# A change to a kernel

A Trainium2 kernel in Tile. Each change is traced through the code before it is run; then its result is given, and at the end why.

## The inputs

From the reference program:

~~~python
kernel_name = 'mk_decoder_preln_d2_seqx_r4_07c152'
~~~

The reference program's inputs, by name, type and shape:

~~~text
x: float32 [8, 512, 256]
ctx_1024: float32 [8, 512, 256]
mask_Bx1xSxS2_ik1: int32 [8, 1, 512, 512]
mask_BxS2_bk0: bool [8, 512]
L0_attn_Wq: float32 [256, 256]
L0_attn_Wk: float32 [256, 256]
L0_attn_Wv: float32 [256, 256]
L0_attn_gamma: float32 [1]
L0_xattn_adj: float32 [512, 512]
L0_xattn_Wq: float32 [256, 256]
L0_xattn_bq: float32 [256]
L0_xattn_Wk: float32 [256, 256]
L0_xattn_bk: float32 [256]
L0_xattn_Wv: float32 [256, 256]
L0_xattn_bv: float32 [256]
L0_xattn_Wo: float32 [256, 256]
L0_xattn_bo: float32 [256]
L0_ffn_wqkv: float32 [2, 256, 1536]
L0_ffn_q_scale: float32 [2, 64]
L0_ffn_k_scale: float32 [2, 64]
L0_ffn_wo: float32 [2, 512, 256]
L0_ffn_ln_g: float32 [2, 256]
L0_ffn_ln_b: float32 [2, 256]
L0_ffn_w1: float32 [2, 256, 1364]
L0_ffn_b1: float32 [2, 1364]
L0_ffn_w2: float32 [2, 682, 256]
L0_ffn_b2: float32 [2, 256]
L1_attn_wq: float32 [256, 256]
L1_attn_bq: float32 [256]
L1_attn_wk: float32 [256, 256]
L1_attn_bk: float32 [256]
L1_attn_wv: float32 [256, 256]
L1_attn_bv: float32 [256]
L1_attn_wo: float32 [256, 256]
L1_attn_bo: float32 [256]
L1_xattn_ln_gamma: float32 [256]
L1_xattn_ln_beta: float32 [256]
L1_xattn_Wq: float32 [256, 512]
L1_xattn_Wkv: float32 [256, 1024]
L1_xattn_Wout: float32 [512, 256]
L1_ffn_router_w: float32 [256, 8]
L1_ffn_w1: float32 [8, 256, 1024]
L1_ffn_w2: float32 [8, 1024, 256]
~~~

## The kernel

This version passes the check below. Parts that the changes do not touch are left out, as marked.

~~~python
import heapq
import itertools
from contextlib import ExitStack, contextmanager, nullcontext
import numpy as np
import concourse.bass as bass
import concourse.tile as tile
from concourse import bass_isa, mybir
from concourse.masks import make_identity
F32 = mybir.dt.float32
F32R = mybir.dt.float32r
BF16 = mybir.dt.bfloat16
I32 = mybir.dt.int32
# ... lines 13 to 19 left out
P = 128
B, S, C = 8, 512, 256
NST = S // P
NT = B * NST
# ... lines 24 to 31 left out
NEXP, CAP, FF = 8, 512, 1024
SUM_MIN, SUM_MAX = 1e-15, 1e15
WSLOT = 4352
class Decoder:
    def __init__(self, ctx, tc, t):
# ... lines 37 to 46 left out
        self.ident = self.alloc(self.const, [P, P], F32, "ident")
        make_identity(nc, self.ident)
# ... lines 49 to 55 left out
    def alloc(self, pool, shape, dtype, tag, bufs=None):
        self.n_names += 1
        return pool.tile(shape, dtype, tag=tag, name=f"{tag}_{self.n_names}", bufs=bufs)
# ... lines 59 to 73 left out
        rows, n = src.shape
# ... lines 75 to 78 left out
    def transpose4(self, srcs, tag="tr"):
        ps = self.bank(tag)
        for i, src in enumerate(srcs):
            self.nc.tensor.transpose(ps[:, i * P : (i + 1) * P], src, self.ident)
        return ps
    def rsqrt(self, pool, out, v, tag):
# ... lines 85 to 88 left out
        nc.vector.reciprocal(out, t)
# ... lines 90 to 118 left out
    def transposed_rows(self, pool, rows, tag, bufs=2):
# ... lines 120 to 174 left out
    def heads_out(self, pool, po, sums, n_heads, d, tag):
        nc = self.nc
        n = n_heads * d
        inv = self.alloc(pool, [P, n_heads], F32, tag + "_inv", bufs=2)
        nc.vector.reciprocal(inv, sums)
        o = self.alloc(pool, [P, n], F32, tag + "_o", bufs=2)
        nc.vector.tensor_tensor(
            o.rearrange("p (h d) -> p h d", d=d),
            po[:, :n].rearrange("p (h d) -> p h d", d=d),
            inv.unsqueeze(2).broadcast_to([P, n_heads, d]),
            ALU.mult,
        )
        ps = self.transpose4([o[:, i * P : (i + 1) * P] for i in range(n // P)], "pj")
        oT = self.alloc(pool, [P, n // P, P], F32, tag + "_oT", bufs=2)
        self.evac(oT.rearrange("p a b -> p (a b)"), ps[:, :n])
        return oT
# ... lines 191 to 194 left out
    def stage_self_attention(self, w):
        nc = self.nc
        wq, wk, wv = w
        with self.tc.tile_pool(name="sa", bufs=2) as pool:
            gamma = self.alloc(pool, [P, 1], F32, "gamma", bufs=1)
            nc.sync.dma_start(gamma, self.t["a_gamma"].broadcast_to([P, 1]))
# ... lines 201 to 227 left out
    def self_item(self, pool, b, i, fT, gT, h, xn, gamma):
# ... lines 229 to 239 left out
        def after():
            scale = self.alloc(pool, [P, 1], F32, "sa_scale", bufs=2)
            nc.vector.reciprocal(scale, total)
# ... lines 243 to 316 left out
    def cross_items(self, pool, b, i, qT, kT, v, bias, wo, bo):
# ... lines 318 to 336 left out
        def after():
            oT = self.heads_out(pool, po[0], sums, 16, 16, "xa")
            ps = self.bank("pj")
            nc.tensor.matmul(ps[:, :C], self.ones[:1, :], bo, start=True, stop=False)
            for k in range(2):
                nc.tensor.matmul(ps[:, :C], oT[:, k, :], wo[:, k, :], start=False, stop=(k == 1))
# ... lines 343 to 372 left out
    def local_attention(self, l, y, w):
        nc, t = self.nc, self.t
        wqkv, wo = w
        with self.tc.tile_pool(name="la", bufs=1) as pool:
# ... lines 377 to 389 left out
            for j, n in ((0, "c_qs"), (1, "c_ks")):
                nc.sync.dma_start(scale[:, j, :], t[n][l : l + 1, :].broadcast_to([P, 64]))
# ... lines 392 to 396 left out
            for b in range(B):
# ... lines 398 to 427 left out
                for i in range(NST):
                    q3 = qk[:, i, :].rearrange("p (h d) -> p h d", d=64)
                    nc.vector.tensor_tensor(
                        q3, q3, rn[:, i * 16 : (i + 1) * 16].unsqueeze(2).broadcast_to([P, 16, 64]), ALU.mult
# ... lines 432 to 437 left out
                    cos = tab["cos"][:, i].unsqueeze(2).broadcast_to([P, 2, 8, 64])
                    sin = tab["sin"][:, i].unsqueeze(2).broadcast_to([P, 2, 8, 64])
# ... lines 440 to 450 left out
    def local_items(self, pool, b, i, qkT, v, mask, y, wo):
# ... lines 452 to 472 left out
        def after():
            oT = self.heads_out(pool, po[0], sums, 8, 64, "la")
            ps = self.bank("pj")
            for k in range(4):
                nc.tensor.matmul(ps[:, :C], oT[:, k, :], wo[:, k, :], start=(k == 0), stop=(k == 3))
# ... lines 478 to 584 left out
    def scaled(self, pool, a, c, tag):
# ... lines 586 to 589 left out
        nc.vector.reciprocal(r, s)
        return s, r
    def stage_quantized_attention(self, w):
        nc, t = self.nc, self.t
        with self.tc.tile_pool(name="qa", bufs=1) as pool:
# ... lines 595 to 603 left out
            with self.tc.tile_pool(name="qa1", bufs=2) as tmp:
# ... lines 605 to 610 left out
                for j in range(4):
                    ps_s = self.bank("pj")
                    wi = self.alloc(tmp, [P, 2, C], F32, "qa_wi")
                    for o in range(2):
                        col = slice(2 * j + o, 2 * j + o + 1)
                        diag = self.alloc(tmp, [P, P], F32, "qa_diag")
                        nc.vector.tensor_scalar(diag, self.ident, ws[:, col], None, ALU.mult)
# ... lines 618 to 675 left out
            with self.tc.tile_pool(name="qa2", bufs=2) as tmp:
                for st in range(NST):
                    for tt in range(B):
                        prod = self.alloc(tmp, [P, B, C], F32, "qa_prod")
                        eng = nc.gpsimd if tt % 2 else nc.vector
                        eng.tensor_tensor(
                            prod, k_by_st[:, st],
                            q[:, tt * NST + st, :].unsqueeze(1).broadcast_to([P, B, C]), ALU.mult,
# ... lines 684 to 688 left out
            with self.tc.tile_pool(name="qa3", bufs=1) as tmp:
# ... lines 690 to 692 left out
                nc.vector.reciprocal(pr, ptop)
# ... lines 694 to 698 left out
            with self.tc.tile_pool(name="qa4", bufs=2) as tmp:
                for st in range(NST):
                    for tt in range(B):
                        prod = self.alloc(tmp, [P, B, 16, 16], F32, "qa_prod")
                        eng = nc.gpsimd if tt % 2 else nc.vector
                        eng.tensor_tensor(
                            prod, v_by_st[:, st].rearrange("p s (h d) -> p s h d", d=16),
                            aw[:, st, tt].rearrange("p h s -> p s h").unsqueeze(3).broadcast_to([P, B, 16, 16]),
# ... lines 707 to 711 left out
            with self.tc.tile_pool(name="qa5", bufs=2) as tmp:
# ... lines 713 to 718 left out
                nc.vector.reciprocal(mr, mtop)
# ... lines 720 to 740 left out
    def bias_rows(self, pool, wsc, xs, bias, n):
# ... lines 742 to 745 left out
        nc.vector.reciprocal(brow, bsc[:1, :])
# ... lines 747 to 750 left out
        ps = self.transpose4([xi[:, :P], xi[:, P:]])
# ... lines 752 to 754 left out
    def integer_softmax(self, pool, aw, qs):
# ... lines 756 to 763 left out
        inv = one("is_inv")
        nc.vector.reciprocal(inv, top)
        nc.vector.tensor_scalar(inv, inv, 127.0, None, ALU.mult)
# ... lines 767 to 770 left out
        for st in range(NST):
# ... lines 772 to 775 left out
            rows_bc = rows.unsqueeze(2).broadcast_to([P, n, B])
# ... lines 777 to 779 left out
            nc.vector.tensor_scalar(x, x, inv, MAGIC, ALU.mult, ALU.add)
# ... lines 781 to 803 left out
    def exponential_constants(self, one, top, qs):
# ... lines 805 to 809 left out
        nc.vector.reciprocal(rs, s)
        nc.vector.tensor_tensor(s2, s, s, ALU.mult)
        nc.vector.reciprocal(rs2, s2)
# ... lines 813 to 825 left out
        nc.vector.reciprocal(ix0, x0)
        nc.vector.tensor_scalar(half, ix0, -0.5, -0.5, ALU.mult, ALU.add)
        k16 = one("is_k16")
        nc.vector.reciprocal(k16, ci)
        nc.vector.tensor_scalar(k16, k16, 32767.0 / 2.0**30, None, ALU.mult)
        return dict(floor_x=floor_x, neg_x0=neg_x0, ix0=ix0, half=half, k16=k16, b=bi, c=ci)
    def share_factors(self, pool, rows):
# ... lines 833 to 836 left out
        nc.vector.reciprocal(rows, rows)
# ... lines 838 to 850 left out
    def stage_media_attention(self, w, out):
        nc, t = self.nc, self.t
        wq, wkv, wo = w
        with self.tc.tile_pool(name="ma", bufs=2) as pool:
# ... lines 855 to 861 left out
            for b in range(B):
# ... lines 863 to 867 left out
                nc.sync.dma_start(keys, t["e_mask"][b : b + 1, :].broadcast_to([P, S]))
# ... lines 869 to 905 left out
    def media_items(self, pool, b, i, qT, kT, v, bias, wo):
# ... lines 907 to 925 left out
        def after():
            oT = self.heads_out(pool, po[0], sums, 8, 64, "ma")
            ps = self.bank("pj")
            for k in range(4):
                nc.tensor.matmul(ps[:, :C], oT[:, k, :], wo[:, k, :], start=(k == 0), stop=(k == 3))
# ... lines 931 to 969 left out
    def route(self, pool, slot_in, slot_out, weight):
# ... lines 971 to 996 left out
        top_bc = top.unsqueeze(2).broadcast_to([P, NT, NEXP])
# ... lines 998 to 1001 left out
        nc.vector.reciprocal(gate, gate)
# ... lines 1003 to 1010 left out
        nc.vector.tensor_tensor(hot, e8, which.unsqueeze(2).broadcast_to([P, NT, NEXP]), ALU.is_equal)
# ... lines 1012 to 1061 left out
        rows = self.alloc(pool, [P, NST, C], F32, "ex_rows")
# ... lines 1063 to 1086 left out
class FastDecoder(Decoder):
# ... lines 1088 to 1094 left out
    def __init__(self, ctx, tc, t):
        super().__init__(ctx, tc, t)
        self.sums = self.alloc(self.dram, [self.N_SUMS, 4, S], F32, "sums")
        self.invs = self.alloc(self.dram, [self.N_SUMS, 4, S], F32, "invs")
        self.n_sums = 0
# ... lines 1100 to 1107 left out
    def stage_self_attention(self, w, ahead):
# ... lines 1109 to 1114 left out
        ) as psum:
            gamma = self.alloc(pool, [P, 1], F32, "gamma", bufs=1)
            nc.sync.dma_start(gamma, self.t["a_gamma"].broadcast_to([P, 1]))
            shift = self.alloc(pool, [P, 1], F32, "sa_shift", bufs=1)
            nc.vector.memset(shift, -self.SHIFT)
            inv = self.alloc(pool, [P, NT], F32, "sa_inv", bufs=1)
# ... lines 1121 to 1145 left out
            def turn(b):
                d = held[b]
                d["xnT"] = self.alloc(pool, [P, 2, S], F32, "sa_xnT")
                for c in range(2):
                    ps = bank("pj")
                    for i in range(NST):
                        nc.tensor.transpose(
                            ps[:, i * P : (i + 1) * P], d["xn"][:, i, c * P : (c + 1) * P], self.ident
# ... lines 1154 to 1186 left out
            def weigh(b):
                d = held[b]
                for j in range(NST):
# ... lines 1190 to 1197 left out
                    nc.vector.reciprocal(inv[:, at : at + 1], ps[:, C : C + 1])
                    nc.vector.tensor_tensor(scale, inv[:, at : at + 1], gamma, ALU.mult)
# ... lines 1200 to 1229 left out
            nc.vector.tensor_scalar(ok, inv, 1.0 / self.SHIFTED_MAX, 1.0 / self.SHIFTED_MIN, ALU.max, ALU.min)
            nc.vector.tensor_tensor(ok, ok, inv, ALU.is_equal)
# ... lines 1232 to 1235 left out
        for tag, shape, bufs in tiles:
# ... lines 1237 to 1288 left out
    def stage_cross_attention(self, ahead):
# ... lines 1290 to 1293 left out
        later = Background()
# ... lines 1295 to 1321 left out
        for e in range(2):
            nc.vector.tensor_tensor(
                qb[:, 2 * e : 2 * e + 2], bq, qsc[:, e : e + 1].broadcast_to([P, 2]), ALU.mult
# ... lines 1325 to 1327 left out
        ps = self.pj()
# ... lines 1329 to 1331 left out
        ps = self.pj()
# ... lines 1333 to 1339 left out
        def prepare(b):
            d = held[b] = {"v": v_pad[b % 2]}
            own = (first, second)[b % 2]
            def load():
# ... lines 1344 to 1349 left out
                nc.sync.dma_start(
                    self.slots[b * CAP : (b + 1) * CAP, :].rearrange("(p r) c -> p r c", p=P),
                    empty.unsqueeze(1).broadcast_to([P, CAP // P, self.WIDE]),
# ... lines 1353 to 1364 left out
            def behind():
                nc.gpsimd.tensor_tensor(x, x, bias.unsqueeze(1).broadcast_to([P, NST, C]), ALU.add)
# ... lines 1367 to 1371 left out
            def turn(c):
                ps = self.pj()
                for i in range(NST):
                    nc.tensor.transpose(
                        ps[:, i * P : (i + 1) * P], d["xn"][:, i, c * P : (c + 1) * P], self.ident
# ... lines 1377 to 1420 left out
            yield [Q[1]]
            yield [V[3], M[2]]
            yield []
            yield [M[3]]
        second = None
        for group in prepare(0):
            for thunk in group:
                thunk()
            yield
        yield Ahead.MAIN
        with self.tc.tile_pool(reuse_waits="tile", name="xa", bufs=2) as pool, self.tc.tile_pool(
            reuse_waits="tile", name="xps", bufs=1, space=PSUM
        ) as psum:
            second = pool
            self.pj = lambda: self.alloc(psum, [P, 512], F32, "pj")
            self.reserve(psum, ("pj", [P, 512], 1), ("po", [P, 512], 1), ("sc", [P, 2, 512], 3))
            v_pad.append(padded(1, pool))
            marks = []
            def paced(thunk):
                with self.tc.issue_after(marks[-2]):
                    thunk()
            def scores(n):
                b, rest = divmod(n, 16)
                G, kt = divmod(rest, 4)
                g, e = divmod(G, 2)
                d = held[b]
                d.setdefault("e", {})[rest] = pair = []
                for p in range(2):
                    pair.append(self.alloc(psum, [P, 2, 512], F32, "sc", bufs=3))
                for m in self.together(4):
                    r = (m + 2) % 4
                    rows = slice(32 * r, 32 * r + 32)
                    nc.tensor.matmul(
                        pair[r // 2][:, r % 2, :], d["k"][rows, g, kt * P : (kt + 1) * P], d["q"][rows, e, g, :],
                        start=True, stop=True,
                    )
            def soften(n):
                b, rest = divmod(n, 16)
                kt = rest % 4
                d = held[b]
                for p in range(2):
                    ex = self.alloc(pool, [P, 2, 512], F32, "x_e", bufs=6)
                    nc.scalar.activation(ex, d["e"][rest][p], AF.Exp)
                    nc.vector.tensor_tensor(
                        ex, ex, d["share"][:, kt, :].unsqueeze(1).broadcast_to([P, 2, 512]), ALU.mult
                    )
                    d["e"][rest][p] = ex
                marks.append(self.newest(mybir.EngineType.DVE))
            def weigh(n):
                b, rest = divmod(n, 16)
                G, kt = divmod(rest, 4)
                g, e = divmod(G, 2)
                d = held[b]
                if kt == 0:
                    d["po"] = self.alloc(psum, [P, 512], F32, "po")
                ex = d["e"].pop(rest)
                for m in self.together(4):
                    r = (m + 2) % 4
                    nc.tensor.matmul(
                        d["po"][32 * r : 32 * r + 32, :], d["v"][:, kt, 8 * g + 2 * r + e, :],
                        ex[r // 2][:, r % 2, :], start=(kt == 0), stop=(kt == 3),
                    )
                if kt == 3:
                    o = self.alloc(pool, [P, S], F32, "x_o", bufs=3)
                    nc.scalar.copy(o, d["po"])
                    if e == 0:
                        d["oT", g] = self.alloc(pool, [P, S], F32, "x_oT", bufs=5)
# ... lines 1488 to 1495 stand in the diff
                            for i in range(NST):
                                later.add(3 + i, lambda i=i: project_out(b, i))
                    def divide(rows):
                        for r in range(4):
                            nc.sync.dma_start(wide[at[r], :], rows[r : r + 1, :].broadcast_to([16, S]))
                        if e == 1:
                            later.add(2, multiply)
                    self.inverted(pool, o[0:P:32, :], later, divide)
            def project_out(b, i):
                ps = self.pj()
                for g in range(2):
                    nc.tensor.matmul(
                        ps[:, :C], held[b]["oT", g][:, i * P : (i + 1) * P], wo[:, g, :],
                        start=(g == 0), stop=(g == 1),
                    )
                x = self.x[:, b * NST + i, :]
                nc.vector.tensor_tensor(x, x, ps[:, :C], ALU.add)
                if i == 0:
                    rows = self.x[:, b * NST : (b + 1) * NST, :]
                    held[b]["norm"] = self.ln_pieces(pool, rows, lambda i: rows[:, i, :], "lt_ln")
                means, roots, normals = held[b]["norm"]
                means[i]()
                if i == NST - 1:
                    nc.sync.dma_start(self.away[b], self.x[:, b * NST : (b + 1) * NST, :])
                    for k, root in enumerate(roots):
                        later.add(1 + k, lambda root=root: paced(root))
                    for k, normal in enumerate(normals):
                        later.add(5 + k // 2, lambda normal=normal: paced(normal))
            turns = iter(range(10**6))
            def at_end():
                if next(turns) % 4 == 0:
                    return self.alloc(psum, [P, 512], F32, "pj")
                return self.alloc(psum, [P, 2, 512], F32, "sc", bufs=3)[:, 0, :]
            n = 16 * B
            ready = None
            for i in range(n + 2):
                if i < n:
                    if i % 16 == 0:
                        ready = prepare(i // 16 + 1) if i // 16 + 1 < B else iter(())
                    scores(i)
                    soften(i)
                if i >= 2:
                    weigh(i - 2)
                for thunk in next(ready, ()):
                    if len(marks) > 1:
                        paced(thunk)
                    else:
                        thunk()
                later.tick(2)
                if i == 1:
                    ahead.step()
                if i == n - 14:
                    early.close()
                if i >= n - 13:
                    paced(lambda: ahead.step(2))
                if i == n - 1:
                    self.pj = at_end
            ahead.step(100)
            later.drain()
    def residual(self, pool, b):
        x = self.alloc(pool, [P, NST, C], F32, "lf_x")
        self.nc.sync.dma_start(x, self.away[b])
        return x
    def local_attention(self, l, y, ahead):
        nc, t = self.nc, self.t
        wqkv, wo = self.load_local_attention(l)
        yield
        later = Background()
# ... lines 1564 to 1571 left out
        for j, n in ((0, "c_qs"), (1, "c_ks")):
            nc.sync.dma_start(scale[:, j, :], t[n][l : l + 1, :].broadcast_to([P, 64]))
# ... lines 1574 to 1579 left out
        def turn(b, k):
# ... lines 1581 to 1587 left out
            for i in range(NST):
                nc.tensor.transpose(
                    ps[:, i * P : (i + 1) * P], y[:, b * NST + i, k * P : (k + 1) * P], self.ident
# ... lines 1591 to 1627 left out
        def rotate(b, i, pieces=(0, 1, 2)):
# ... lines 1629 to 1632 left out
            cos = tab["cos"][:, i].unsqueeze(2).broadcast_to([P, 2, 8, 64])
            sin = tab["sin"][:, i].unsqueeze(2).broadcast_to([P, 2, 8, 64])
            if 0 in pieces:
                nc.vector.tensor_tensor(
                    q3, q3, rn.unsqueeze(2).broadcast_to([P, 16, 64]), ALU.mult
# ... lines 1638 to 1646 left out
        def turn_heads(b, i):
            d = held[b]
            for j in range(2):
                ps = self.pj()
                for c in range(4):
                    at = (4 * j + c) * P
                    nc.tensor.transpose(
                        ps[:, c * P : (c + 1) * P], d["rows", i][:, at : at + P], self.ident
# ... lines 1655 to 1682 left out
                [one((p, 2, 2), (r, 3)), one((t, 2))],
                [one((p, 3, 2)), one((t, 3))],
            ]
        second = None
        yield
        for thunks in prepare(0):
            for thunk in thunks:
                thunk()
                yield
        yield Ahead.MAIN
        with self.tc.tile_pool(
            reuse_waits="tile", name="la", bufs=2, side=sides[1]
        ) as pool, self.tc.tile_pool(reuse_waits="tile", name="lps", bufs=1, space=PSUM) as psum:
            second = pool
            self.pj = lambda: self.alloc(psum, [P, 512], F32, "pj", bufs=2)
            one, two = [P, 512], [P, 2, 512]
            if l:
                self.reserve(psum, ("sc", two, 2), ("pj", one, 2), ("po", one, 1), ("sum", one, 1))
            else:
                self.reserve(psum, ("sum", one, 1), ("po", one, 1), ("sc", two, 2), ("pj", one, 2))
            mask = self.alloc(pool, [P, NST, P], F32, "la_mask", bufs=1)
            nc.gpsimd.memset(mask, 1.0)
            for j in range(NST):
                sign = -1 if j % 2 else 1
                nc.gpsimd.affine_select(
                    out=mask[:, j, :], in_=mask[:, j, :], pattern=[[sign, P]], compare_op=ALU.is_ge,
                    fill=0.0, base=0, channel_multiplier=-sign,
                )
            mask = mask.rearrange("p j k -> p (j k)")
            def scores(n):
                b, c = divmod(n, 4)
                d = held[b]
                both = [self.alloc(psum, [P, 2, 512], F32, "sc", bufs=2) for half in range(2)]
                for m in self.together(8):
                    half, jj, r = m // 4, m // 2 % 2, m % 2
                    j = 2 * half + jj
                    to = min((j + 2) * P, S)
                    rows = slice(64 * r, 64 * r + 64)
                    nc.tensor.matmul(
                        both[half][:, r, jj * 256 : jj * 256 + to - j * P],
                        d["qkT"][rows, 4 + c, j * P : (j + 1) * P], d["qkT"][rows, c, j * P : to],
                        start=True, stop=True,
                    )
                for half, ps in enumerate(both):
                    n_cols = 384 if half else 512
                    ex = self.alloc(pool, [P, 2, 512], F32, "la_e", bufs=6)
                    nc.scalar.activation(ex[:, :, :n_cols], ps[:, :, :n_cols], AF.Exp, scale=-1.0)
                    nc.vector.tensor_tensor(
                        ex[:, :, :n_cols], ex[:, :, :n_cols],
                        mask[:, :n_cols].unsqueeze(1).broadcast_to([P, 2, n_cols]), ALU.mult,
                    )
                    d["e", 2 * c + half] = ex
            def over_keys(out, lhsT, ex, half, jj):
                j = 2 * half + jj
                to = min((j + 2) * P, S)
                nc.tensor.matmul(
                    out[:, j * P : to], lhsT(j), ex[:, jj * 256 : jj * 256 + to - j * P],
                    start=(j == 0), stop=(j == 3), skip_group_check=True,
                )
            def weigh(n):
                b, c = divmod(n, 4)
                d = held[b]
                d["po"] = self.alloc(psum, [P, 512], F32, "po")
                for m in self.together(8):
                    half, jj, r = m // 4, m // 2 % 2, m % 2
                    at = 128 * c + 64 * r
                    over_keys(
# ... lines 1750 to 1756 stand in the diff
                ps = self.alloc(psum, [P, 512], F32, "sum")
                for m in self.together(16):
                    hf, jj, r = m // 8, m // 4 % 2, m % 4
                    over_keys(
                        ps[32 * r : 32 * r + 32, :], lambda j: self.ones[:, :32],
                        d["e", 2 * (c - 1 + r // 2) + hf][:, r % 2, :], hf, jj,
                    )
                total = self.alloc(pool, [P, S], F32, "la_total")
                nc.scalar.copy(total, ps)
                def divide(rows):
                    for j in range(2):
                        oT = d["oT", c - 1 + j] = self.alloc(pool, [P, S], F32, "la_oT", bufs=6)
                        self.times_rows(pool, oT, d["o", c - 1 + j], rows[2 * j : 2 * j + 2, :], later)
                    if c == 3:
                        later.add(2, lambda: due.extend((b, i) for i in range(NST)))
                self.inverted(pool, total[0:P:32, :], later, divide)
            def project_out(b, i, ended=False):
                ps = self.pj() if ended else self.alloc(psum, [P, 512], F32, "sum")
                for c in range(4):
                    nc.tensor.matmul(
                        ps[:, :C], held[b]["oT", c][:, i * P : (i + 1) * P], wo[:, c, :],
                        start=(c == 0), stop=(c == 3),
                    )
                yt = y[:, b * NST + i, :]
                with self.tc.high_priority(self.AT_ONCE):
                    nc.vector.tensor_tensor(yt, yt, ps[:, :C], ALU.add)
            n = 8 * B
            ahead.step()
            due = []
            for pair in range(0, n + 2, 2):
                if pair < n:
                    if pair % 8 == 0:
                        ready = prepare(pair // 8 + 1) if pair // 8 + 1 < B else [()] * 8
                    scores(pair // 2)
                if pair >= 2:
                    weigh(pair // 2 - 1)
                for i in (pair, pair + 1):
                    with self.in_turn():
                        later.tick(1)
                    if i < n:
                        for thunk in ready[i % 8]:
                            with self.in_turn():
                                thunk()
                                later.tick(1)
                    if i == pair and due:
                        with self.in_turn():
                            project_out(*due.pop(0))
                    if i == n - 6:
                        early.close()
                    if i > n - 6:
                        with self.in_turn():
                            ahead.step()
            ahead.step(100)
            later.drain()
            for tile in due:
                project_out(*tile, ended=True)
    def local_ffn(self, l, y, ahead):
        nc, t = self.nc, self.t
        w1, w2 = self.load_local_ffn(l)
        last = l == 1
        yield
        with self.tc.tile_pool(
            name="lf", bufs=2, reuse_waits="tile", side="left" if last else "right"
        ) as pool:
            gb = self.alloc(pool, [P, 4], F32, "lf_gb", bufs=1)
            b1 = self.alloc(pool, [P, 2 * NHC - 1], F32, "lf_b1", bufs=1)
# ... lines 1823 to 1888 left out
            def turned(b):
                d = held[b]
                hnT = d["hnT"] = self.alloc(pool, [P, 2, S], F32, "lf_hnT")
                for c in range(2):
                    ps = self.pj()
                    for i in range(NST):
                        nc.tensor.transpose(
                            ps[:, i * P : (i + 1) * P], d["hn"][:, i, c * P : (c + 1) * P], self.ident
# ... lines 1897 to 1991 left out
    def integer_weights(self, pool, w):
# ... lines 1993 to 1999 left out
        ident = tile_("ident", [P, P], BF16)
        nc.vector.tensor_copy(ident, self.ident)
# ... lines 2002 to 2007 left out
        quads = self.ident.rearrange("p (q e d) -> p e q d", q=4, e=2)
        for e in range(2):
            nc.vector.tensor_reduce(even[:, e : e + 1], quads[:, e], AX.XY, ALU.add)
        at = tile_("at", [P, 4])
        spots = self.ident.rearrange("p (i k t) -> p k i t", i=NST, k=4)
# ... lines 2013 to 2024 left out
        with self.tc.tile_pool(reuse_waits="tile", name="qw0", bufs=2) as tmp:
            bias = self.alloc(tmp, [P, 4 * C], F32, "qw_bias", bufs=1)
            for j, n in enumerate(("d_bq", "d_bk", "d_bv", "d_bo")):
                nc.sync.dma_start(bias[:, j * C : (j + 1) * C], t[n].broadcast_to([P, C]))
            for j in range(4):
                ps_s = self.bank("pj")
                wi = self.alloc(tmp, [P, 2, C], F32, "qw_wi")
                for o in range(2):
                    col = slice(2 * j + o, 2 * j + o + 1)
                    diag = self.alloc(tmp, [P, P], F32, "qw_diag")
                    nc.vector.tensor_scalar(diag, self.ident, ws[:, col], None, ALU.mult)
# ... lines 2036 to 2040 left out
                nc.vector.reciprocal(rb[:, j * C : (j + 1) * C], ps_s[:, :C])
# ... lines 2042 to 2057 left out
    def bias_parts(self, out, rb, inv, tag):
        nc, part = self.nc, self.ident[:, :3]
        n = rb.shape[1]
        with self.tc.tile_pool(reuse_waits="tile", name=tag, bufs=1) as tmp:
# ... lines 2062 to 2064 left out
            nc.vector.tensor_scalar(v, rb, inv, MAGIC, ALU.mult, ALU.add)
# ... lines 2066 to 2076 left out
    def stage_quantized_attention(self, w):
        nc, q = self.nc, self.q
        wT, ident, ones, magic = q["wT"], q["ident"], q["ones"], q["magic"]
        tc = self.tc
        with tc.tile_pool(reuse_waits="tile", name="qa", bufs=1) as pool:
# ... lines 2082 to 2096 left out
            ) as psum:
# ... lines 2098 to 2115 left out
                def rows(i):
                    ps = [self.alloc(psum, [P, B, P], BF16, "tr", bufs=2) for c in range(2)]
                    for half in range(2):
# ... lines 2119 to 2130 left out
                        for c in range(2):
                            for j in range(4):
                                nc.tensor.transpose(
                                    ps[c][:, 4 * half + j], xi[:, j, c * P : (c + 1) * P], ident
# ... lines 2135 to 2192 left out
                def value_rows(i, half):
# ... lines 2194 to 2206 left out
                    nc.vector.tensor_tensor(
                        f, ps.rearrange("p a (b c) -> p (a b) c", c=C),
                        vrow.unsqueeze(1).broadcast_to([P, 4, C]), ALU.mult,
# ... lines 2210 to 2224 left out
            ) as psum:
                low = self.alloc(tmp, [P, 16, 4, B], BF16, "qa_low")
                nc.vector.tensor_scalar(
                    low, q["at"].unsqueeze(1).unsqueeze(3).broadcast_to([P, 16, 4, B]), -1.0, self.LOW,
                    ALU.add, ALU.mult,
                )
                for n in range(8):
                    ps = self.alloc(psum, [P, 4, 512], F32, "sc")
                    for r in range(4):
                        nc.tensor.matmul(
                            ps[:, r], ident, low.rearrange("p a b c -> p (a b c)"),
# ... lines 2236 to 2259 left out
            ) as psum:
# ... lines 2261 to 2273 left out
                nc.vector.reciprocal(pr, ptop)
# ... lines 2275 to 2285 left out
            ) as psum:
# ... lines 2287 to 2294 left out
                def turn(n):
                    a = aw[:, n]
                    nc.vector.tensor_scalar(a, a, pr, MAGIC, ALU.mult, ALU.add)
                    wide = self.alloc(tmp, [P, 16, 4, 4, B], BF16, "qa_wide")
                    for k in range(4):
                        nc.scalar.activation(
                            wide[:, :, :, k, :].rearrange("p a r s -> p r a s"), a, AF.Identity,
# ... lines 2302 to 2304 left out
                    for half in range(2):
                        ps = self.alloc(psum, [P, 8, P], BF16, "tr", bufs=4)
                        for i in range(8):
                            nc.tensor.transpose(
                                ps[:, i], wide[:, 8 * half + i].rearrange("p r k s -> p (r k s)"), ident
# ... lines 2310 to 2344 left out
            nc.vector.reciprocal(mr, mtop)
# ... lines 2346 to 2349 left out
            nc.vector.reciprocal(osc_inv, osc)
# ... lines 2351 to 2354 left out
            ) as psum:
                orow = self.alloc(tmp, [P, C], F32, "qa_orow_s", bufs=1)
                for n in range(0, 8, 2):
                    ps = [self.alloc(psum, [P, 8, P], BF16, "tr", bufs=4) for c in range(2)]
                    for h in range(2):
# ... lines 2360 to 2363 left out
                        for c in range(2):
                            for m in range(4):
                                nc.tensor.transpose(
                                    ps[c][:, 4 * h + m], mi[:, m, c * P : (c + 1) * P], ident
# ... lines 2368 to 2377 left out
                for b in range(B):
# ... lines 2379 to 2388 left out
                    with self.tc.issue_after(ahead) if b else nullcontext():
                        nc.vector.tensor_tensor(o, ps, orow.unsqueeze(1).broadcast_to([P, NST, C]), ALU.mult)
# ... lines 2391 to 2407 left out
        ps = self.alloc(psum, [P, 1, S], F32, tag, bufs=bufs)
        at = slice(g * P, (g + 1) * P)
# ... lines 2410 to 2416 left out
    def keys_values(self, pool, psum, rows, room, tag, bufs, outs=None):
# ... lines 2418 to 2453 left out
    def integer_softmax(self, pool, aw, qs, tops):
# ... lines 2455 to 2460 left out
        inv = one("is_inv")
        nc.vector.reciprocal(inv, top)
        nc.vector.tensor_scalar(inv, inv, 127.0, None, ALU.mult)
# ... lines 2464 to 2466 left out
        for i in range(4):
# ... lines 2468 to 2470 left out
            rows_bc = rows.unsqueeze(2).broadcast_to([P, n, B])
# ... lines 2472 to 2475 left out
            nc.scalar.activation(x, x, AF.Identity, bias=magic[:, 0:1], scale=inv)
# ... lines 2477 to 2498 left out
    def stage_media_attention(self, w, out):
        nc, t = self.nc, self.t
        wq, wkv, wo = w
        later = Background()
        with self.tc.tile_pool(reuse_waits="tile", name="ma", bufs=2) as pool, self.tc.tile_pool(
            reuse_waits="tile", name="mps", bufs=1, space=PSUM
        ) as psum:
# ... lines 2506 to 2512 left out
            route = self.routing(pool, psum, later, out)
            def prepare(b):
# ... lines 2515 to 2526 left out
                def turn(c):
                    ps = self.alloc(psum, [P, 512], F32, "pj", bufs=2)
                    for i in range(NST):
                        nc.tensor.transpose(
                            ps[:, i * P : (i + 1) * P], d["xn"][:, i, c * P : (c + 1) * P], self.ident
# ... lines 2532 to 2568 left out
            def weigh(n):
# ... lines 2570 to 2586 left out
                if b == B - 1:
                    spread_sums(d, c)
                    if c == 3:
                        for i in range(NST):
                            project_out(b, i)
# ... lines 2592 to 2602 left out
                def divide(rows):
                    for j in range(2):
                        oT = d["oT", c - 1 + j] = self.alloc(pool, [P, S], F32, "ma_oT", bufs=6)
                        self.times_rows(pool, oT, d["o", c - 1 + j], rows[2 * j : 2 * j + 2, :], later)
                    if c == 3:
                        for i in range(NST):
                            later.add(4, lambda i=i: project_out(b, i))
                self.inverted(pool, total[0:P:32, :], later, divide)
            def spread_sums(d, c):
# ... lines 2612 to 2617 left out
                inv = self.alloc(pool, [P, S], F32, "ma_total")
                nc.vector.reciprocal(inv, ps)
                oT = d["oT", c] = self.alloc(pool, [P, S], F32, "ma_oT", bufs=6)
                nc.vector.tensor_tensor(oT, d["o", c], inv, ALU.mult)
                nc.sync.dma_start(
                    self.invs[self.n_sums, 2 * (c % 2) : 2 * (c % 2) + 2, :], inv[0:P:64, :]
                )
                self.n_sums += c % 2
            def project_out(b, i):
                ps = self.alloc(psum, [P, 512], F32, "pj", bufs=2)
                for c in range(4):
                    nc.tensor.matmul(
                        ps[:, :C], held[b]["oT", c][:, i * P : (i + 1) * P], wo[:, c, :],
                        start=(c == 0), stop=(c == 3),
                    )
                x = self.x[:, b * NST + i, :]
                nc.vector.tensor_tensor(x, x, ps[:, :C], ALU.add)
                if i == NST - 1:
                    route(b)
# ... lines 2637 to 2640 left out
            for pair in range(0, n + 2, 2):
# ... lines 2642 to 2649 left out
                for i in (pair, pair + 1):
# ... lines 2651 to 2655 left out
                    with self.in_turn():
                        later.tick(2)
            later.drain()
# ... lines 2659 to 2676 left out
    def routing(self, pool, psum, later, out):
# ... lines 2678 to 2691 left out
        def route(b):
# ... lines 2693 to 2713 left out
            def turn(c):
                ps = self.alloc(psum, [P, 512], F32, "pj", bufs=2)
                for i in range(NST):
                    nc.tensor.transpose(
                        ps[:, i * P : (i + 1) * P], d["rows"][:, i, c * P : (c + 1) * P], self.ident
# ... lines 2719 to 2730 left out
            def choose():
# ... lines 2732 to 2735 left out
                wide = top.unsqueeze(2).broadcast_to([P, NST, NEXP])
                nc.vector.tensor_tensor(hot, d["logits"], wide, ALU.is_equal)
                nc.vector.tensor_tensor(ex, ex, wide, ALU.subtract)
# ... lines 2739 to 2741 left out
                nc.vector.tensor_tensor(
                    hot, e8, which.unsqueeze(2).broadcast_to([P, NST, NEXP]), ALU.is_equal
                )
                nc.vector.tensor_reduce(top, ex, AX.X, ALU.add)
                nc.vector.reciprocal(gate, top)
# ... lines 2747 to 2777 left out
                nc.vector.tensor_scalar(d["to"], slot, self.NOWHERE, None, ALU.add)
# ... lines 2779 to 2790 left out
            later.add(1, stats)
            later.add(2, norm)
            later.add(3 + slow, lambda: turn(0))
            later.add(4 + slow, lambda: turn(1))
            later.add(5 + slow, logits)
            later.add(6 + slow, choose)
            later.add(8 + 2 * slow, count)
            later.add(9 + 2 * slow, place)
            for i in range(NST):
                later.add(10 + 2 * slow + i, lambda i=i: send(i))
# ... lines 2801 to 2805 left out
    def stage_moe(self, w, out):
# ... lines 2807 to 2809 left out
        ) as psum:
# ... lines 2811 to 2813 left out
                parts = [(slice(0, NST), slice(0, self.WIDE))]
                if e == 0:
                    parts = [(slice(i, i + 2), slice(0, C)) for i in range(0, NST, 2)]
                    parts.append((slice(0, NST), slice(C, self.WIDE)))
                for i, c in parts:
                    ins = nc.sync.dma_start(rows[:, i, c], slots[:, i, c]).ins
                    for other in self.sent:
                        self.wait_for(ins, other)
                return rows
            def turn(rows):
                rowsT = self.alloc(pool, [P, 2, CAP], F32, "ex_rowsT")
                for c in range(2):
                    ps = self.alloc(psum, [P, 512], F32, "tr")
                    for i in range(NST):
                        nc.tensor.transpose(
                            ps[:, i * P : (i + 1) * P], rows[:, i, c * P : (c + 1) * P], self.ident
                        )
                    nc.vector.tensor_copy(rowsT[:, c, :], ps)
                to = self.alloc(pool, [P, NST], U32, "ex_to")
                nc.vector.tensor_copy(to, rows[:, :, self.WIDE - 1])
                return rowsT, to
            rows = take(0)
            rowsT, to = turn(rows)
            for e in range(NEXP):
                w1, w2 = w
                if e + 1 < NEXP:
                    rows_next = take(e + 1)
                    w = self.load_expert(e + 1)
                hT = self.alloc(pool, [P, FF // P, CAP], F32, "ex_hT")
                for f in range(FF // P):
                    ps = self.alloc(psum, [P, 512], F32, "up")
                    for k in range(2):
                        nc.tensor.matmul(
                            ps, w1[:, k, f * P : (f + 1) * P], rowsT[:, k, :], start=(k == 0), stop=(k == 1)
                        )
                    nc.scalar.activation(hT[:, f, :], ps, AF.Gelu_apprx_tanh)
                if e + 1 < NEXP:
                    rowsT, to_next = turn(rows_next)
                for i in range(NST):
                    ps = self.alloc(psum, [P, 512], F32, "po")
                    for f in range(FF // P):
                        nc.tensor.matmul(
                            ps[:, :C], hT[:, f, i * P : (i + 1) * P], w2[:, f, :],
                            start=(f == 0), stop=(f == FF // P - 1),
                        )
                    o = self.alloc(pool, [P, C], F32, "ex_o", bufs=6)
                    nc.vector.scalar_tensor_tensor(
                        o, ps[:, :C], rows[:, i, 2 * C : 2 * C + 1], rows[:, i, C : 2 * C], ALU.mult, ALU.add
                    )
                    nc.gpsimd.indirect_dma_start(
                        out, bass.IndirectOffsetOnAxis(ap=to[:, i : i + 1], axis=0), o, None,
                        bounds_check=B * S - 1, oob_is_err=False,
                    )
                if e + 1 < NEXP:
                    rows, to = rows_next, to_next
                if e == 1:
                    self.guard(pool, psum)
    def inverted(self, pool, rows, later, then):
        nc = self.nc
        at = self.n_sums
        self.n_sums += 1
        small = self.alloc(pool, [P, 16], F32, "x_sums", bufs=3)
        inv = self.alloc(pool, [P, 16], F32, "x_inv", bufs=3)
        nc.sync.dma_start(self.sums[at], rows)
        nc.sync.dma_start(small, self.sums[at].rearrange("r (a c) -> (r a) c", c=16))
        def invert():
            nc.vector.reciprocal(inv, small)
# ... lines 2881 to 2886 stand in the diff
        n = rows.shape[0]
        for r in range(n):
            part = slice(r * P // n, (r + 1) * P // n)
            nc.sync.dma_start(wide[part, :], rows[r : r + 1, :].broadcast_to([P // n, S]))
        later.add(2, lambda: nc.gpsimd.tensor_tensor(out, o, wide, ALU.mult))
    def guard(self, pool, psum):
        nc = self.nc
        assert self.n_sums == self.N_SUMS
        n = self.N_SUMS * 4 * S // P
        self.bad = self.alloc(self.const, [1, 1], I32, "g_bad")
        r = self.alloc(pool, [P, n], F32, "g_r", bufs=1)
        c = self.alloc(pool, [P, n], F32, "g_c", bufs=1)
        least = self.alloc(pool, [P, 1], F32, "g_least", bufs=1)
        nc.sync.dma_start(
            r.rearrange("p (n c) -> p n c", c=16), self.invs.rearrange("n r (a c) -> (r a) n c", c=16)
        )
        nc.vector.tensor_scalar(c, r, 1.0 / SUM_MAX, 1.0 / SUM_MIN, ALU.max, ALU.min)
        nc.vector.tensor_tensor(c, c, r, ALU.is_equal)
        nc.vector.tensor_reduce(least, c, AX.X, ALU.min)
        nc.vector.tensor_tensor(least, least, self.ok, ALU.min)
        ps = self.alloc(psum, [P, 512], F32, "tr")
        nc.tensor.matmul(ps[:1, :1], least, self.ones[:, :1], start=True, stop=True)
        nc.vector.tensor_scalar(self.bad, ps[:1, :1], float(P), None, ALU.is_lt)
    def out_of_bounds(self):
        return self.nc.values_load(self.bad[0:1, 0:1], min_val=0, max_val=1)
class Ahead:
    MAIN = "main"
    def __init__(self, gen):
        self.gen, self.at_main, self.result = gen, gen is None, None
    def step(self, n=1):
        while n and not self.at_main:
            self.at_main = next(self.gen) is self.MAIN
            n -= 1
    def run(self):
        self.step(10**6)
        assert next(self.gen, None) is None
class Background:
    def __init__(self):
        self.now, self.n, self.heap = 0, 0, []
    def add(self, delay, thunk):
        heapq.heappush(self.heap, (self.now + delay, self.n, thunk))
        self.n += 1
    def tick(self, most):
        while most and self.heap and self.heap[0][0] <= self.now:
            heapq.heappop(self.heap)[2]()
            most -= 1
        self.now += 1
    def drain(self):
        while self.heap:
            self.tick(1)
def stages(d, out):
    w = d.load_self_attention()
    d.clear_slots()
    w_next = d.load_cross_attention()
    with d.banks():
        d.stage_self_attention(w)
    w, w_next = w_next, d.load_local_attention(0)
    with d.banks():
        d.stage_cross_attention(w)
    with d.banks():
        w = d.stage_local_transformer(w_next, d.load_quantized_attention)
    w_next = d.load_media_attention()
    with d.banks():
        d.stage_quantized_attention(w)
    w, w_next = w_next, d.load_expert(0)
    with d.banks():
        d.stage_media_attention(w, out)
# ... lines 2954 to 3094 left out
~~~

## The check

Each version is built for the chip and then run in the instruction-level simulator with its race detector on. The run must end, and the outputs must be finite and agree with the reference within bounds. A version can fail by a data race, a semaphore race, a deadlock, NaN or inf, wrong values, a read of memory that it has not written, or a refusal by the build. The simulator fills memory that was never written with NaN and refuses most reads of bytes that still belong to an earlier tile. Tile gives a tile its slot at its first write; tiles of one tag take their slots in the order in which the code first writes them, while other ready work may be reordered; a deadlock over slots is found when the kernel is built. The race detector takes semaphore waits and drains, with what follows from them, as order. Queue order serves between TensorE's matmuls and transposes, except in the row-tile case below; on another engine it does not order a compute instruction's write after an earlier compute instruction's read, whatever the distance. It also counts as data races, when nothing orders them, two engines on one PSUM bank and 32-partition quadrant, reads included; two matmuls from different row tiles of one tiling mode into one bank and quadrant; and two Pool instructions in which different Q7 cores both read or both write the same 16 partitions, the cores being counted from each operand's start partition. A wait on an engine's compute instruction covers its earlier compute instructions. Most reads of SBUF or PSUM bytes last written under another tensor's name are refused, padding included.

## Change 1, to the kernel above

~~~diff
--- before.py
+++ after.py
@@ -1488,8 +1488,20 @@
                         d["wide", g] = self.alloc(pool, [P, S], F32, "x_wide")
                     oT, wide = d["oT", g], d["wide", g]
                     at = [slice(32 * r + 16 * e, 32 * r + 16 * e + 16) for r in range(4)]
-                    for r in range(4):
-                        nc.sync.dma_start(oT[at[r], :], o[32 * r + 1 : 32 * r + 17, :])
+                    def join():
+                        for r in range(4):
+                            nc.sync.dma_start(oT[at[r], :], o[32 * r + 1 : 32 * r + 17, :])
+                    if (b, g) == (B - 1, 1):
+                        if e == 0:
+                            def joined():
+                                join()
+                                for i in range(NST):
+                                    later.add(1 + i, lambda i=i: project_out(b, i))
+                            self.last_divided(pool, o, wide, later, joined)
+                        else:
+                            self.last_spread(pool, o, join)
+                        return
+                    join()
                     def multiply():
                         nc.gpsimd.tensor_tensor(oT, oT, wide, ALU.mult)
                         if g == 1:
@@ -1750,7 +1762,7 @@
                         d["po"][64 * r : 64 * r + 64, :], lambda j: d["v"][:, j, at : at + 64],
                         d["e", 2 * c + half][:, r, :], half, jj,
                     )
-                o = d["o", c] = self.alloc(pool, [P, S], F32, "la_o", bufs=3)
+                o = d["o", c] = self.alloc(pool, [P, S], F32, "la_o", bufs=4)
                 nc.scalar.copy(o, d["po"])
                 if c % 2 == 0:
                     return
@@ -2881,6 +2893,32 @@
             nc.sync.dma_start(self.invs[at].rearrange("r (a c) -> (r a) c", c=16), inv)
         later.add(3, invert)
         later.add(5, lambda: then(self.invs[at]))
+    def last_divided(self, pool, o, wide, later, join):
+        self.heads = self.alloc(pool, [P, P], F32, "x_heads", bufs=1)
+        self.nc.gpsimd.tensor_copy(
+            self.heads.rearrange("p (r m) -> p r m", m=32),
+            self.ident[:, 0:P:32].unsqueeze(2).broadcast_to([P, 4, 32]),
+        )
+        def divide(rows):
+            for r in range(4):
+                self.nc.sync.dma_start(
+                    wide[32 * r : 32 * r + 32, :], rows[r : r + 1, :].broadcast_to([32, S])
+                )
+            later.add(2, multiply)
+        def multiply():
+            self.nc.gpsimd.tensor_tensor(o, o, wide, ALU.mult)
+            join()
+        self.inverted(pool, o[0:P:32, :], later, divide)
+    def last_spread(self, pool, o, join):
+        nc = self.nc
+        ps = self.pj()
+        nc.tensor.matmul(ps, self.heads, o, start=True, stop=True)
+        inv = self.alloc(pool, [P, S], F32, "x_wide")
+        nc.vector.reciprocal(inv, ps)
+        nc.vector.tensor_tensor(o, o, inv, ALU.mult)
+        join()
+        nc.sync.dma_start(self.invs[self.n_sums], inv[0:P:32, :])
+        self.n_sums += 1
     def times_rows(self, pool, out, o, rows, later):
         nc = self.nc
         wide = self.alloc(pool, [P, S], F32, "x_wide", bufs=2)
~~~

### Trace

1. The hunks in order.
 - Hunk 1, cross-attention `weigh`: the four DMAs into `oT` move into `join`. For `(b, g) == (B - 1, 1)`, e=0 goes to `last_divided`, e=1 goes to `last_spread`, and the function returns.
 - Hunk 2: tag `la_o` goes from 3 to 4 buffers, 2048 bytes more per partition in pool `la`.
 - Hunk 3, `last_divided`: new tile `x_heads` [128,128] in pool `xa` (512 bytes per partition), an `inverted` call, four DMAs into `wide`, and a Pool multiply on `o`.
 - Hunk 3, `last_spread`: one PSUM tile from `self.pj()`, a third user of tag `x_wide`, a row of `self.invs`, and one step of `self.n_sums`.

2. Which trips take the new path? n = 128. `weigh(i - 2)` reaches kt=3 at rest 3, 7, 11 and 15. For b=0, `weigh(3)` has g=0 and e=0, so `join()` is called at once and the old flow follows. A middle trip, `weigh(63)` (b=3, rest=15), has g=1 and e=1 but b is not 7: also the old flow. For b=7, `weigh(115)` and `weigh(119)` are g=0, old flow. `weigh(123)` at i=125 calls `last_divided`; `weigh(127)` at i=129 calls `last_spread`. The old tail after `self.inverted(...)` in `weigh` is empty, so the `return` skips only the direct `join()`, `multiply`, `divide` and that call.

3. Does `project_out(7, i)` get emitted before both halves of `oT` are written? `later.now` is 125 during `weigh(123)`. `inverted` adds `invert` for 128 and `then` for 130. The last loop trip is i=129, whose tick runs only entries due by 129, so `divide` comes in `later.drain()`. It adds `multiply` for at least 132, which calls `joined`; that issues the e=0 DMAs and adds the projections for at least 133. `last_spread` was issued at i=129. Rows 32r to 32r+15 come from `joined` and rows 32r+16 to 32r+31 from the e=1 `join`, so all 128 are written first.

4. Is `oT` of g=0 finished by then? `weigh(119)` at i=121 puts its `divide` at 126 and its `multiply` two ticks later. The heap goes by due time and then by number, so backlog cannot put the later chain of step 3 ahead of it. The projection comes after that multiply even if both slide.

5. Do closures mix the two values of e? `at`, `oT`, `o` and `join` are locals of one call of `weigh`. The `join` kept from trip 123 holds `at` with e=0; trip 127 makes its own. The parameter called `join` inside `last_divided` is `joined`, which calls the inner one. No recursion and no late binding, and `lambda i=i` pins i.

6. The arithmetic of `heads`: `self.ident[:, 0:P:32]` is [128,4]; broadcast to [128,4,32] it matches `heads` seen as "p (r m)". So heads[p, 32r+m] is 1 only for p=32r. The matmul gives ps[m', :] = o[32*(m'//32), :], the sum of the block. After the reciprocal and `tensor_tensor(o, o, inv, ALU.mult)`, rows 32r+1 to 32r+16 are divided by their own sum. In `last_divided`, row r of `invs[at]` is spread over 32 partitions, giving the same factor for e=0.

7. The matmul now contracts over rows 32r+17 to 32r+31 of `o`, which nothing read before. Could they be NaN? `o` is a copy of all of `po`, and `po` has 32 rows for each r from `d["v"][:, kt, 8 * g + 2 * r + e, :]`. Every v column was already read by a matmul and every `po` row by `nc.scalar.copy`. An unwritten column would already have failed the passing kernel. Finite times 0 adds nothing.

8. Slots of `x_wide`, two from the pool's `bufs=2`. First writes in code order: wide(6,1) about tick 116 to 118, wide(7,0) at about 122, `inv` at i=129, wide(7,1) in the drain. The tile of (7,1) is created before `inv` but written after it, and the slot is given at the first write. `inv` takes the slot of wide(6,1), whose last reader is the Pool multiply around tick 120. wide(7,1) needs one slot from wide(7,0) or `inv`; the former's multiply is emitted earlier by step 4, and the latter's readers at i=129 depend on nothing in the drain. There is no cycle.

9. Slots of `x_o`, three: 115, 119, 123, 127. o(123) now lives until the drain. o(127) takes the slot of o(115), whose readers are its `join` and its sums DMA, issued at once. Tag `x_oT` has five; (7,1) is now first written at i=129 by the e=1 DMAs, still after (7,0), and (6,*) are consumed by projections before.

10. PSUM: `self.pj` became `at_end` at i=127, so `last_spread` gets either a `pj` tile or half 0 of an `sc` tile, [128,512] fp32, one bank. The matmul covers it whole with `start=True, stop=True`. One VectorE reciprocal reads it, a single PSUM input. Tile orders reuse of an `sc` slot after its readers. The extra turn only shifts the rotation of `next(turns) % 4`, and each such tile has an independent reader.

11. Engines and operands: `gpsimd.tensor_copy` and `gpsimd.tensor_tensor` touch SBUF only, all starting at partition 0, so Q7 cores keep their own partitions. The in-place Pool write of `o` follows the DMA read of `o[0:P:32, :]`; Tile tracks that dependency and puts a wait there. `heads`, written by Pool and read by TensorE, is tracked in the same way, as are the VectorE chain reciprocal, multiply, and the `join` DMAs. The DMA from `inv[0:P:32, :]` steps partitions in dim 0 only, which the Trainium skill's DMA rules require.

12. The guard: `assert self.n_sums == self.N_SUMS`. Each of the two trips still adds exactly one. `invs` at the index that `last_spread` takes is [4, 512], filled by `inv[0:P:32, :]` of [4, 512]. `sums` at that index is left unwritten, but its only printed reader is inside `inverted`, which is not called for it. `guard` reads `invs` alone.

13. `la_o` with four buffers only loosens slot waits. The cost is 2048 bytes in `la` and 512 in `xa`. Either total depends on pools and tags left out, including `prepare` and the pools that `ahead` opens on the other side, so it cannot be formed.

14. Weighing: no race, slot cycle or wrong factor was followed to a failure. The riskiest new access is the write of wide(7,1) after `inv` has taken a slot of its tag; the earlier Pool multiplies that free wide(6,1) and wide(7,0) close it. The projection order is closed by `later.add(1 + i, ...)` standing inside `joined`. What remains is SBUF space in the unseen pools. The forecast is a pass.

Verdict before the run: it passes the check (chance of passing: 85 in 100).

### Result

The version passed the check. It also gave the right result on a Trainium2 chip.

## Why change 1 passed

A near version read memory that it had not written, or went out of bounds:

~~~text
RuntimeError: Attempt to read data for sbuf tensor x_oT_1320_5018 (id: 785) accessed memory that's potentially conflicting with
  - x_oT_1018_3834 (line 58, 
~~~

From that version to this one:

~~~diff
--- before.py
+++ after.py
@@ -1494,9 +1494,11 @@
                     if (b, g) == (B - 1, 1):
                         if e == 0:
-                            self.last_divided(pool, o, wide, later, join)
+                            def joined():
+                                join()
+                                for i in range(NST):
+                                    later.add(1 + i, lambda i=i: project_out(b, i))
+                            self.last_divided(pool, o, wide, later, joined)
                         else:
                             self.last_spread(pool, o, join)
-                            for i in range(NST):
-                                later.add(1 + i, lambda i=i: project_out(b, i))
                         return
                     join()
~~~

`project_out(b, i)` for b=7 reads all 128 rows of `held[b]["oT", g]`, and `oT` of g=1 is filled in two halves at different times. `last_spread` writes the e=1 rows at i=129. The e=0 rows wait for `divide` (due 130) and `multiply` (due 132), which ends in `joined`. What keeps this right is that `later.add(1 + i, lambda i=i: project_out(b, i))` stands inside `joined`, after `join()`. No projection is queued before the last four DMAs are emitted, whatever the backlog.

The near version queued the same lambdas after `self.last_spread(pool, o, join)`, at now=129, so the first was due at 130. In `drain`, with one thunk per tick, it could come out before the `multiply` of 132. The matmul then read an `x_oT` tile of which only the e=1 rows were written. The slot's other rows still belonged to an earlier tile of the tag, as the message's `x_oT_1320_5018` against `x_oT_1018_3834` says. The reading instruction is not in the message; the projection matmul is the likely one. With `bufs=5` the older tile is likely that of b=5, g=0. The rule, that the simulator refuses most reads of bytes that still belong to an earlier tile, comes from the check, and the message shows such a refusal.

The trace in hindsight. Step 3 decided it, with the order due 130, 132, then 133, and it is the order that the near version broke. One step is false. Step 8 says "wide(6,1) about tick 116 to 118": its first write is the `divide` of the e=0 trip, `weigh(107)` at i=109, hence 114 at the earliest; 118 is the e=1 `divide`. The order of slots it draws still holds: multiplies due at 120 and 128, `inv` at 129, wide(7,1) from 130. Step 13 left the SBUF total open because pools are left out; the passing build settles that. The result also settles the finiteness argument of step 7, whose `padded` body is not printed, and the uncounted `N_SUMS` of step 12.

To carry over. When a change delays one half of a tile's writes into a delayed-thunk queue, compute the due times of both writers and of the reader, and check that the reader is queued from the writer that is emitted last.
